# A change to a kernel

A Trainium2 kernel in Tile for eight cores. Each change is traced through the code before it is run; then its result is given, and at the end why.

## The inputs

From the reference program:

~~~python
kernel_name = 'mk_vit_tower_postln_d1_tok_img512_r4_b3beee'
~~~

The reference program's inputs, by name, type and shape, before any split over the cores:

~~~text
x: bfloat16 [128, 64, 64, 3]
L0_tok_conv_w: bfloat16 [16, 16, 15, 128]
L0_tok_conv_b: bfloat16 [128]
L0_tok_gamma: bfloat16 [128]
L0_tok_beta: bfloat16 [128]
L0_tok_dense_w: bfloat16 [128, 128]
L0_tok_dense_b: bfloat16 [128]
L0_attn_w_qkv: bfloat16 [384, 128]
L0_attn_w_o: bfloat16 [128, 128]
L0_ffn_Wr: bfloat16 [128, 4]
L0_ffn_br: bfloat16 [4]
L0_ffn_Wgate: bfloat16 [4, 128, 4]
L0_ffn_bgate: bfloat16 [4, 4]
L0_ffn_W1: bfloat16 [16, 128, 512]
L0_ffn_W3: bfloat16 [16, 128, 512]
L0_ffn_W2: bfloat16 [16, 512, 128]
~~~

## The kernel

This version passes the check below.

~~~python
from concourse import mybir
BF = mybir.dt.bfloat16
F16 = mybir.dt.float16
F32 = mybir.dt.float32
I32 = mybir.dt.int32
ALU = mybir.AluOpType
ACT = mybir.ActivationFunctionType
AX = mybir.AxisListType
def _tap(name, ap):
    pass
def input_shard_spec():
    return {"x": (("core_a", "core_b", "hbm"), None, None, None)}
def _compute(tc, ins, mine, sb, ps, done):
    nc = tc.nc
    V, S, G, T = nc.vector, nc.scalar, nc.gpsimd, nc.tensor
    def sbt(shape, dt, name):
        return sb.tile(shape, dt, name=name)
    x = ins["x"]
    cw4 = ins["L0_tok_conv_w"]
    cwh = cw4[:].rearrange("(h i) j s d -> h (i j) (s d)", h=2)
    X = sbt([128, 8 * 192], BF, "X")
    wt = sbt([128, 5, 2, 384], BF, "wt")
    wh = sbt([128, 2, 128], BF, "wh")
    Xr = sbt([128, 192], BF, "Xr")
    Xh = sbt([128, 4, 2, 64], BF, "Xh")
    warm = sbt([128, 128], BF, "warm")
    ident = sbt([128, 128], F32, "ident")
    tiny = sbt([128, 4], F32, "tiny")
    V.memset(ident[:], 1.0)
    V.memset(warm[:], 0.0)
    V.memset(wt[96:128, 3, 1, :], 0.0)
    V.memset(wt[0:32, 4, 0, :], 0.0)
    V.memset(wt[96:128, 1, :, :], 0.0)
    V.memset(wt[0:1, 2, :, :], 0.0)
    V.memset(wh[:], 0.0)
    V.memset(Xr[:], 0.0)
    V.memset(tiny[:], -0.5)
    nhalf = tiny[:, 0:1]
    V.memset(Xh[:], 0.0)
    V.memset(Xh[0:64, :, 0, 48:49], 1.0)
    def wide(n):
        return warm[:].unsqueeze(1).broadcast_to([128, n, 128])
    xh = x[:].rearrange("b (p h i) w c -> h (b p) (i w c)", p=4, h=2)
    xrow = x[:].rearrange("b i w c -> (b i) (w c)")
    def cslice(rows, cols):
        return cwh[:, rows, cols].rearrange("h p f -> p h f")
    nc.sync.dma_start(out=X[0:64, :], in_=xh[0])
    nc.scalar.dma_start(out=X[64:128, :], in_=xh[1])
    nc.sync.dma_start(out=wt[:, 0, :, :], in_=cslice(slice(0, 128), slice(0, 384)))
    nc.scalar.dma_start(out=wt[0:112, 3, :, :], in_=cslice(slice(16, 128), slice(1152, 1536)))
    nc.sync.dma_start(out=wt[16:128, 4, :, :], in_=cslice(slice(0, 112), slice(1536, 1920)))
    nc.scalar.dma_start(out=wt[0:112, 1, :, :], in_=cslice(slice(1, 113), slice(384, 768)))
    nc.sync.dma_start(out=wt[112:128, 3, 0, :], in_=cwh[1, 0:16, 1152:1536])
    nc.sync.dma_start(out=wt[0:16, 4, 1, :], in_=cwh[0, 112:128, 1536:1920])
    nc.sync.dma_start(out=wt[16:128, 2, :, :], in_=cslice(slice(15, 127), slice(768, 1152)))
    nc.sync.dma_start(out=wt[112:127, 1, :, :], in_=cslice(slice(113, 128), slice(384, 768)))
    nc.sync.dma_start(out=wt[1:16, 2, :, :], in_=cslice(slice(0, 15), slice(768, 1152)))
    qkvb = sbt([128, 3, 128], BF, "qkvb")
    nc.sync.dma_start(out=qkvb[:], in_=ins["L0_attn_w_qkv"][:].rearrange("(s o) i -> o s i", s=3))
    dwb = sbt([128, 128], BF, "dwb")
    nc.sync.dma_start(out=dwb[:], in_=ins["L0_tok_dense_w"][:])
    colb = sbt([128, 4], BF, "colb")
    for i, n in enumerate(("L0_tok_gamma", "L0_tok_beta", "L0_tok_dense_b")):
        nc.sync.dma_start(out=colb[:, i:i + 1], in_=ins[n][:].unsqueeze(1))
    wob = sbt([128, 128], BF, "wob")
    nc.sync.dma_start(out=wob[:], in_=ins["L0_attn_w_o"][:])
    wrb = sbt([128, 20], BF, "wrb")
    nc.sync.dma_start(out=wrb[:, 0:4], in_=ins["L0_ffn_Wr"][:])
    nc.sync.dma_start(out=wrb[:, 4:20].rearrange("d (g e) -> d g e", g=4), in_=ins["L0_ffn_Wgate"][:].rearrange("g d e -> d g e"))
    rbb = sbt([128, 20], BF, "rbb")
    nc.sync.dma_start(out=rbb[:, 0:4], in_=ins["L0_ffn_br"][:].unsqueeze(0).broadcast_to([128, 4]))
    nc.sync.dma_start(out=rbb[:, 4:20], in_=ins["L0_ffn_bgate"][:].rearrange("g e -> (g e)").unsqueeze(0).broadcast_to([128, 16]))
    w1 = sbt([128, 16, 512], BF, "w1")
    w3 = sbt([128, 16, 512], BF, "w3")
    w2 = sbt([128, 16, 512], BF, "w2")
    for q in range(4):
        e = slice(4 * q, 4 * q + 4)
        nc.sync.dma_start(out=w1[:, e, :], in_=ins["L0_ffn_W1"][e].rearrange("e p h -> p e h"))
        nc.sync.dma_start(out=w3[:, e, :], in_=ins["L0_ffn_W3"][e].rearrange("e p h -> p e h"))
        nc.sync.dma_start(out=w2[:, e, :], in_=ins["L0_ffn_W2"][e].rearrange("e (p k) d -> p e (k d)", k=4))
    S.activation(tiny[:, 1:2], tiny[:, 0:1], ACT.Exp)
    pi = sbt([128, 3], I32, "pi")
    G.iota(pi[:, 0:1], pattern=[[0, 1]], base=0, channel_multiplier=1)
    G.affine_select(out=ident[:], in_=ident[:], pattern=[[-1, 128]], compare_op=ALU.is_equal, fill=0.0, base=0, channel_multiplier=1)
    hm = sbt([128, 8, 16], F16, "hm")
    G.memset(hm[:], 1.0)
    G.affine_select(out=hm[:], in_=hm[:], pattern=[[-16, 8], [0, 16]], compare_op=ALU.is_ge, fill=0.0, base=0, channel_multiplier=1)
    G.affine_select(out=hm[:], in_=hm[:], pattern=[[16, 8], [0, 16]], compare_op=ALU.is_ge, fill=0.0, base=15, channel_multiplier=-1)
    nc.gpsimd.dma_start(out=Xr[1:64, :], in_=xrow[15:15 + 16 * 63:16, :])
    nc.gpsimd.dma_start(out=Xr[64:127, :], in_=xrow[16:16 + 16 * 63:16, :])
    for h in range(2):
        nc.gpsimd.dma_start(out=wh[64:112, h, :], in_=cw4[15 * h, :, 9 + 3 * h:12 + 3 * h, :])
    for h in range(2):
        nc.gpsimd.dma_start(out=wh[0:24, h, :], in_=cw4[h * 8:h * 8 + 8, 0, 3:6, :])
        nc.gpsimd.dma_start(out=wh[24:48, h, :], in_=cw4[h * 8:h * 8 + 8, 15, 6:9, :])
    nc.gpsimd.dma_start(out=wh[48:49, 0, :], in_=ins["L0_tok_conv_b"][:].unsqueeze(0))
    avg = sbt([128, 128], F32, "avg")
    G.memset(avg[:], 1.0 / 128)
    vx = sbt([128, 2, 2, 4, 96], F16, "vx")
    G.memset(vx[:], 0.0)
    hm32 = sbt([128, 8, 16], F32, "hm32")
    G.tensor_copy(hm32[:], hm[:])
    dq = sbt([128, 16], F32, "dq")
    def cols(ap):
        return ap.rearrange("p g (b r) -> p g b r", b=2)[:, :, :, 0:16]
    def win(ap, h):
        return ap[:, h // 2, 32 * (h % 2):32 * (h % 2) + 32]
    idb = sbt([128, 128], BF, "idb")
    V.tensor_copy(idb[:], ident[:])
    idh = sbt([128, 128], F16, "idh")
    pm = sbt([128, 4], F32, "pm")
    V.tensor_scalar(out=pi[:, 1:2], in0=pi[:, 0:1], scalar1=3, scalar2=None, op0=ALU.bitwise_and)
    V.tensor_scalar(out=pi[:, 2:3], in0=pi[:, 0:1], scalar1=15, scalar2=None, op0=ALU.bitwise_and)
    pf = sbt([128, 2], F32, "pf")
    V.tensor_copy(pf[:], pi[:, 1:3])
    V.tensor_scalar(out=pm[:, 0:1], in0=pf[:, 0:1], scalar1=0.5, scalar2=None, op0=ALU.is_gt)
    V.tensor_scalar(out=pm[:, 1:2], in0=pf[:, 0:1], scalar1=2.5, scalar2=None, op0=ALU.is_lt)
    V.tensor_scalar(out=pm[:, 2:3], in0=pf[:, 1:2], scalar1=14.5, scalar2=None, op0=ALU.is_lt)
    V.tensor_scalar(out=pm[:, 3:4], in0=pf[:, 1:2], scalar1=0.5, scalar2=None, op0=ALU.is_gt)
    wps = ps.tile([128, 512], F32, name="wps", tag="a")
    for _ in range(7):
        T.matmul(wps[:], warm[:], wide(4), start=True, stop=True)
    X4 = X[:].rearrange("p (i w c) -> p i w c", i=8, w=64)
    Xp = sbt([128, 4, 3, 128], BF, "Xp")
    for c in (0, 1, 2):
        dst = Xp[:, :, c, :].rearrange("p x (i j) -> p i x j", i=8)
        src = X4[:, :, :, c].rearrange("p i (x j) -> p i x j", x=4)
        (S.copy if c == 2 else V.tensor_copy)(dst, src)
    xT = sbt([128, 4, 2, 256], BF, "xT")
    def flip(c, bank, eng):
        xp = ps.tile([128, 4, 2, 64], BF, name="xp", tag=bank)
        for px in range(4):
            src = Xp[:, px, c, :] if c < 3 else Xh[:, px].rearrange("p a k -> p (a k)")
            T.transpose(xp[:, px].rearrange("k h b -> k (h b)"), src, idb[:])
        dst = xT[:, c].rearrange("k h (b x) -> k x h b", x=4)
        (V.tensor_copy if eng is V else S.copy)(dst, xp[:])
    flip(0, "e", V)
    flip(1, "f", S)
    flip(2, "g", V)
    V.tensor_copy(Xh[:, 1:4, 0, 0:24].rearrange("p x (i c) -> p x i c", c=3), X4[:, :, 15:63:16, :].rearrange("p i w c -> p w i c"))
    V.tensor_copy(Xh[:, 0:3, 0, 24:48].rearrange("p x (i c) -> p x i c", c=3), X4[:, :, 16:64:16, :].rearrange("p i w c -> p w i c"))
    for r in range(2):
        pr = slice(64 * r, 64 * r + 64)
        V.tensor_scalar(
            out=Xh[pr, :, 1, 0:48], in0=Xr[pr, :].rearrange("p (x k) -> p x k", x=4),
            scalar1=pm[pr, r:r + 1], scalar2=None, op0=ALU.mult)
    for s in (1, 2):
        V.tensor_scalar(out=wt[:, s], in0=wt[:, s], scalar1=pm[:, s + 1:s + 2], scalar2=None, op0=ALU.mult)
    V.tensor_copy(idh[:], ident[:])
    order = [(s, kt) for s in (0, 3, 4, 1, 2) for kt in range(6)]
    ys_ = [ps.tile([128, 128], F32, name="y", tag="ah"[t]) for t in range(2)]
    def conv():
        for n, (s, kt) in enumerate(order):
            if n % 6 == 0:
                for t in range(2):
                    for (s_, k_) in order[n:n + 6]:
                        T.matmul(ys_[t][:], xT[:, k_ // 2, k_ % 2, t * 128:t * 128 + 128], wt[:, s_, k_ % 2, (k_ // 2) * 128:(k_ // 2) * 128 + 128], start=(n == 0 and k_ == 0), stop=False)
                if n == 6:
                    flip(3, "e", S)
                    setup0()
        for t in range(2):
            for h in range(2):
                T.matmul(ys_[t][:], xT[:, 3, h, t * 128:t * 128 + 128], wh[:, h, :], start=False, stop=(h == 1))
        yield 0.15
        setup1()
        fill(4)
    col = sbt([128, 4], F32, "col")
    dw = sbt([128, 128], F32, "dw")
    voT = sbt([128, 2, 128], F32, "voT")
    wqm = sbt([128, 8, 128], BF, "wqm")
    A = sbt([128, 8, 128], BF, "A")
    wr = sbt([128, 20], F32, "wr")
    rb = sbt([128, 20], F32, "rb")
    wrc = sbt([128, 20], F32, "wrc")
    big = sbt([128, 2, 128], F32, "big")
    hmf = sbt([128, 8], F32, "hmf")
    def setup0():
        V.tensor_copy(hmf[:], hm[:, :, 0])
        V.tensor_reduce(out=dq[:], in_=ident[:].rearrange("p (h q) -> p q h", h=8), axis=AX.X, op=ALU.add)
        for h in range(8):
            if h % 2:
                S.activation(wqm[:, h, :], qkvb[:, 0, :], ACT.Copy, scale=hmf[:, h:h + 1])
            else:
                V.tensor_scalar(out=wqm[:, h, :], in0=qkvb[:, 0, :], scalar1=hmf[:, h:h + 1], scalar2=None, op0=ALU.mult)
        S.copy(dw[:], dwb[:])
        S.copy(col[:, 0:3], colb[:, 0:3])
    def setup1():
        for g in range(2):
            ap_ = ps.tile([128, 4, 128], F32, name="ap_", tag="eg"[g])
            for h in range(4):
                T.matmul(ap_[:, h, :], wqm[:, 4 * g + h, :], qkvb[:, 1, :], start=True, stop=True)
            S.copy(A[:, 4 * g:4 * g + 4, :], ap_[:])
        wtp = ps.tile([128, 2, 128], BF, name="wtp", tag="e")
        T.transpose(wtp[:, 0, :], qkvb[:, 2, :], idb[:])
        T.transpose(wtp[:, 1, :], wob[:], idb[:])
        S.copy(voT[:], wtp[:])
    def setup2():
        S.copy(wr[:], wrb[:])
        S.copy(rb[:], rbb[:])
        wmp = ps.tile([128, 20], F32, name="wmp", tag="h")
        T.matmul(wmp[:], avg[:], wr[:], start=True, stop=True)
        V.tensor_tensor(out=wrc[:], in0=wr[:], in1=wmp[:], op=ALU.subtract)
    def fill(n):
        idle = ps.tile([128, 512], F32, name="idle", tag="f")
        for _ in range(n):
            T.matmul(idle[:, 0:256], warm[:], wide(2), start=True, stop=True)
    def rstd(dst, mvt, eps):
        vv = sb.tile([128, 1], F32, name="vv", bufs=4)
        V.tensor_scalar(out=vv[:], in0=mvt[:, 1:2], scalar1=eps, scalar2=None, op0=ALU.add)
        G.tensor_tensor(out=dst, in0=vv[:], in1=nhalf, op=ALU.pow)
    h2h = sbt([128, 2, 128], F16, "h2h")
    h2T = sbt([128, 256], F16, "h2T")
    tw = sbt([128, 2, 16], F32, "tw")
    routed = set()
    begun = []
    def chain(t):
        def w(shape, name, dt=F32):
            return sb.tile([128] + shape, dt, name=name, bufs=2)
        banks = dict(zip(
            ("yp", "hp", "zp0", "zp1", "vp", "sc", "ptp", "rr", "rq", "cx", "lp", "h2p"),
            ("c", "b", "d", "c", "b", "d", "c", "b", "a", "c", "d", "c") if t == 0 else
            ("g", "h", "h", "g", "e", "h", "g", "f", "e", "g", "e", "g")))
        def pst(name, shape, dt=F32):
            return ps.tile([128] + shape, dt, name=name, tag=banks[name])
        ts = slice(t * 128, (t + 1) * 128)
        y = ys_[t]
        def stats(mvt, src):
            st = w([6], "st")
            V.bn_stats(out=st[:], in_=src)
            yield 0.25
            V.bn_aggr(out=mvt, in_=st[:])
            yield 0.2
        mv = w([2], "mv")
        rs = w([1], "rs")
        yield from stats(mv[:], y[:])
        rstd(rs[:], mv, 1e-3)
        yield 0.95
        yn = w([128], "yn")
        if t == 0:
            V.tensor_scalar(out=yn[:], in0=y[:], scalar1=mv[:, 0:1], scalar2=rs[:], op0=ALU.subtract, op1=ALU.mult)
        else:
            nb = w([1], "nb")
            V.scalar_tensor_tensor(out=nb[:], in0=mv[:, 0:1], scalar=-1.0, in1=rs[:], op0=ALU.mult, op1=ALU.mult)
            S.activation(yn[:], y[:], ACT.Identity, scale=rs[:], bias=nb[:])
        _tap("yn%d" % t, yn[:])
        yield 0.5
        yp = pst("yp", [128])
        T.transpose(yp[:], yn[:], ident[:])
        if t == 1:
            fill(2)
        yield 0.3
        yT = w([128], "yT")
        if t == 0:
            V.tensor_scalar(out=yT[:], in0=yp[:], scalar1=col[:, 0:1], scalar2=col[:, 1:2], op0=ALU.mult, op1=ALU.add)
        else:
            S.activation(yT[:], yp[:], ACT.Identity, scale=col[:, 0:1], bias=col[:, 1:2])
        yield 0.5
        hp = pst("hp", [128])
        T.matmul(hp[:], dw[:], yT[:], start=True, stop=True)
        yield 0.4
        hT = w([128], "hT")
        hTb = w([128], "hTb", BF)
        if t == 0:
            V.tensor_scalar(out=hTb[:], in0=hp[:], scalar1=col[:, 2:3], scalar2=None, op0=ALU.add)
            S.activation(hT[:], hp[:], ACT.Identity, bias=col[:, 2:3], scale=1.0)
        else:
            S.activation(hTb[:], hp[:], ACT.Identity, bias=col[:, 2:3], scale=1.0)
            V.tensor_scalar(out=hT[:], in0=hp[:], scalar1=col[:, 2:3], scalar2=None, op0=ALU.add)
            fill(1)
        _tap("hT%d" % t, hT[:])
        yield 0.4
        Zs = w([8, 8, 16], "Zs", BF)
        for g in range(2):
            zp = pst("zp%d" % g, [4, 8, 16])
            for h in range(4):
                T.matmul(zp[:, h].rearrange("p i q -> p (i q)"), A[:, 4 * g + h, :], hTb[:], start=True, stop=True)
            (V.tensor_copy if g else S.copy)(Zs[:, :, 4 * g:4 * g + 4, :].rearrange("p i h q -> p h i q"), zp[:])
            yield 0.3
        vp = pst("vp", [128])
        T.matmul(vp[:], hT[:], voT[:, 0, :], start=True, stop=True)
        yield 0.5
        vhi = cols(vx[:, t, 0])
        vlo = cols(vx[:, t, 1])
        vph = vp[:].rearrange("p (g b v) -> p g b v", g=4, b=2)
        sc = pst("sc", [8, 16])
        for i in range(8):
            T.matmul(sc[:, i, :], Zs[:, i].rearrange("p h q -> p (h q)"), hTb[:, i * 16:(i + 1) * 16], start=True, stop=True)
        S.copy(vhi, vph)
        if t == 1:
            fill(2)
        yield 0.3
        mx = w([8], "mx_")
        V.tensor_reduce(out=mx[:], in_=sc[:], axis=AX.X, op=ALU.max)
        yield 0.1
        V.tensor_tensor(out=vlo, in0=vph, in1=vhi, op=ALU.subtract)
        yield 0.2
        sm_ = w([8, 16], "sm_")
        V.tensor_tensor(out=sm_[:], in0=sc[:], in1=mx[:].unsqueeze(2).broadcast_to([128, 8, 16]), op=ALU.subtract)
        yield 0.3
        pe = w([8, 16], "pe", F16)
        S.activation(pe[:], sm_[:], ACT.Exp, scale=0.25)
        rr = pst("rr", [128])
        T.matmul(rr[:], hT[:], ident[:], start=True, stop=False, skip_group_check=True)
        rq = pst("rq", [128])
        T.matmul(rq[:], ident[:], hT[:], start=True, stop=False, skip_group_check=True)
        yield 0.3
        ptp = pst("ptp", [128], F16)
        T.transpose(ptp[:], pe[:].rearrange("p i k -> p (i k)"), idh[:])
        yield 0.05
        z = w([8], "z")
        V.tensor_reduce(out=z[:], in_=pe[:], axis=AX.X, op=ALU.add)
        yield 0.2
        pt = w([8, 16], "pt", F16)
        S.copy(pt[:], ptp[:].rearrange("p (h q) -> p h q", h=8))
        yield 0.35
        PT = w([8, 8, 16], "PT", F16)
        for g in range(2):
            V.tensor_tensor(
                out=PT[:, 4 * g:4 * g + 4], in0=pt[:, 4 * g:4 * g + 4, :].unsqueeze(2).broadcast_to([128, 4, 8, 16]),
                in1=hm[:].unsqueeze(1).broadcast_to([128, 4, 8, 16]), op=ALU.mult)
            yield 0.4
        rz = w([8], "rz")
        V.reciprocal(rz[:], z[:])
        yield 0.05
        Dz = w([8, 16], "Dz")
        V.tensor_tensor(
            out=Dz[:], in0=rz[:].unsqueeze(2).broadcast_to([128, 8, 16]), in1=dq[:].unsqueeze(1).broadcast_to([128, 8, 16]), op=ALU.mult)
        cx = pst("cx", [2, 128])
        for h in range(8):
            r = slice(32 * (h // 2), 32 * (h // 2) + 32)
            for k in range(2):
                T.matmul(cx[r, 0, :], win(vx[:, t, k], h), PT[:, h].rearrange("p i q -> p (i q)"), start=(h % 2 + k == 0), stop=(h % 2 + k == 2), skip_group_check=True, tile_position=(0, r.start))
        T.matmul(cx[:, 1, :], hm32[:].rearrange("p h q -> p (h q)"), Dz[:].rearrange("p i q -> p (i q)"), start=True, stop=True, skip_group_check=True)
        rzT = w([128], "rzT")
        S.copy(rzT[:], cx[:, 1, :])
        yield 0.7
        ct = w([128], "ct")
        V.tensor_tensor(out=ct[:], in0=cx[:, 0, :], in1=rzT[:], op=ALU.mult)
        yield 0.4
        T.matmul(rr[:], ct[:], voT[:, 1, :], start=False, stop=True, skip_group_check=True)
        T.matmul(rq[:], voT[:, 1, :], ct[:], start=False, stop=True, skip_group_check=True)
        if t == 1:
            setup2()
        yield 0.4
        mv2 = w([2], "mv2")
        rs2 = w([1], "rs2")
        rT = w([128], "rT")
        S.copy(rT[:], rq[:])
        if t == 1:
            S.activation(tiny[:, 2:3], tiny[:, 0:1], ACT.Silu)
        yield from stats(mv2[:], rr[:])
        rstd(rs2[:], mv2, 1e-5)
        lp = pst("lp", [20])
        T.matmul(lp[:], rT[:], wrc[:], start=True, stop=True)
        yield 0.95
        V.tensor_scalar(out=h2h[:, t, :], in0=rr[:], scalar1=mv2[:, 0:1], scalar2=rs2[:], op0=ALU.subtract, op1=ALU.mult)
        yield 0.35
        lg = w([5, 4], "lg")
        V.scalar_tensor_tensor(
            out=lg[:].rearrange("p g k -> p (g k)"), in0=lp[:], scalar=rs2[:], in1=rb[:], op0=ALU.mult, op1=ALU.add)
        _tap("lg%d" % t, lg[:].rearrange("p g k -> p (g k)"))
        h2p = pst("h2p", [128], F16)
        T.transpose(h2p[:], h2h[:, t, :], idh[:])
        S.copy(h2T[:, ts], h2p[:])
        yield 0.15
        if t == 0:
            ffn(now[0] + 0.1)
            begun.append(t)
        def b4(ap):
            return ap.unsqueeze(2).broadcast_to([128, 5, 4])
        if t == 1:
            yield 4.0
        m1 = w([5], "m1")
        V.tensor_reduce(out=m1[:], in_=lg[:], axis=AX.X, op=ALU.max)
        yield 0.2
        Ls = w([5, 4], "Ls")
        V.tensor_tensor(out=Ls[:], in0=lg[:], in1=b4(m1[:]), op=ALU.subtract)
        yield 0.2
        ee = w([5, 4], "ee")
        i1 = w([5, 4], "i1")
        V.tensor_scalar(out=i1[:], in0=Ls[:], scalar1=0.0, scalar2=None, op0=ALU.is_ge)
        th = w([5, 4], "th")
        S.activation(th[:], Ls[:], ACT.Tanh, scale=0.5)
        yield 0.3
        dn = w([5, 4], "dn")
        V.tensor_scalar(out=dn[:], in0=th[:], scalar1=-1.0, scalar2=1.0, op0=ALU.mult, op1=ALU.add)
        yield 0.2
        rdn = w([5, 4], "rdn")
        V.reciprocal(rdn[:], dn[:])
        yield 0.2
        V.scalar_tensor_tensor(out=ee[:], in0=th[:], scalar=1.0, in1=rdn[:], op0=ALU.add, op1=ALU.mult)
        yield 0.2
        e2 = w([5, 4], "e2")
        V.scalar_tensor_tensor(out=e2[:], in0=i1[:], scalar=-2.0, in1=ee[:], op0=ALU.mult, op1=ALU.add)
        sm = w([5], "sm")
        V.tensor_reduce(out=sm[:], in_=ee[:], axis=AX.X, op=ALU.add)
        yield 0.2
        m2 = w([5], "m2")
        V.tensor_reduce(out=m2[:], in_=e2[:], axis=AX.X, op=ALU.max)
        u = w([5], "u")
        V.tensor_scalar(out=u[:], in0=sm[:], scalar1=0.9, scalar2=-1.0, op0=ALU.mult, op1=ALU.add)
        q1 = w([5], "q1")
        V.tensor_scalar(out=q1[:], in0=sm[:], scalar1=1e-9, scalar2=1.0, op0=ALU.mult, op1=ALU.add)
        yield 0.2
        ac = w([5], "ac")
        V.tensor_tensor(out=ac[:], in0=u[:], in1=m2[:], op=ALU.is_ge)
        i2 = w([5, 4], "i2")
        V.tensor_tensor(out=i2[:], in0=e2[:], in1=b4(m2[:]), op=ALU.is_equal)
        yield 0.2
        m2a = w([5], "m2a")
        V.tensor_tensor(out=m2a[:], in0=ac[:], in1=m2[:], op=ALU.mult)
        yield 0.2
        den = w([5], "den")
        V.tensor_tensor(out=den[:], in0=m2a[:], in1=q1[:], op=ALU.add)
        a2 = w([5, 4], "a2")
        V.tensor_tensor(out=a2[:], in0=i2[:], in1=b4(m2a[:]), op=ALU.mult)
        yield 0.2
        rd = w([5], "rd")
        V.reciprocal(rd[:], den[:])
        a12 = w([5, 4], "a12")
        V.tensor_tensor(out=a12[:], in0=a2[:], in1=i1[:], op=ALU.add)
        yield 0.2
        aw = w([5, 4], "aw")
        V.tensor_tensor(out=aw[:], in0=a12[:], in1=b4(rd[:]), op=ALU.mult)
        yield 0.2
        V.scalar_tensor_tensor(
            out=tw[:, t, :].rearrange("p (g k) -> p g k", k=4), in0=aw[:, 1:5, :], scalar=0.5,
            in1=aw[:, 0, :].unsqueeze(2).broadcast_to([128, 4, 4]), op0=ALU.mult, op1=ALU.mult)
        routed.add(t)
        _tap("tw%d" % t, tw[:, t, :])
        yield 0.1
    def ffn(base):
        h1, h3, sg, gg, yp, yo = {}, {}, {}, {}, {}, {}
        late, ready = [], []
        def up1(n):
            t, e = divmod(n, 16)
            h1[n] = ps.tile([128, 4, 128], F32, name="h1", tag="ab"[n % 2])
            for k in range(4):
                T.matmul(h1[n][:, k, :], w1[:, e, k::4], h2T[:, t * 128:t * 128 + 128], start=True, stop=True)
        def silu(n):
            sg[n] = sb.tile([128, 4, 128], BF, name="sg", bufs=4)
            S.activation(sg[n][:], h1[n][:], ACT.Silu)
        def up3(n):
            t, e = divmod(n, 16)
            h3[n] = ps.tile([128, 4, 128], F32, name="h3", tag="cd"[n % 2])
            for k in range(4):
                T.matmul(h3[n][:, k, :], w3[:, e, k::4], h2T[:, t * 128:t * 128 + 128], start=True, stop=True)
        def gate(n):
            gg[n] = sb.tile([128, 4, 128], BF, name="gg", bufs=4)
            V.tensor_tensor(out=gg[n][:], in0=h3[n][:], in1=sg[n][:], op=ALU.mult)
        def down(n):
            e = n % 16
            yp[n] = ps.tile([128, 128], F32, name="yp2", tag="ef"[n % 2])
            for k in range(4):
                T.matmul(yp[n][:], gg[n][:, k, :], w2[:, e, k * 128:(k + 1) * 128], start=(k == 0), stop=(k == 3))
        def scale(n):
            t, e = divmod(n, 16)
            if e == 15:
                return
            yo[n] = sb.tile([128, 128], F16, name="yo", bufs=8)
            if t in routed:
                S.activation(yo[n][:], yp[n][:], ACT.Copy, scale=tw[:, t, e:e + 1])
            else:
                S.copy(yo[n][:], yp[n][:])
                late.append(n)
        def add(n):
            ready.append(n)
            while ready and ready[0] // 16 in routed:
                k = ready.pop(0)
                t, e = divmod(k, 16)
                if e == 15:
                    V.scalar_tensor_tensor(out=big[:, t, :], in0=yp[k][:], scalar=tw[:, t, 15:16], in1=big[:, t, :], op0=ALU.mult, op1=ALU.add)
                    start(last(t), 0.25)
                    return
                if k in late:
                    G.tensor_tensor(out=yo[k][:], in0=yo[k][:], in1=tw[:, t, e:e + 1].to_broadcast([128, 128]), op=ALU.mult)
                G.tensor_tensor(out=big[:, t, :], in0=h2h[:, t, :] if e == 0 else big[:, t, :], in1=yo[k][:], op=ALU.add)
        for n in range(32):
            for delay, step in ((0.0, up1), (0.45, silu), (0.85, up3), (1.3, gate), (2.45, down), (2.9, scale), (3.3, add)):
                at(base + 0.8 * n + delay, step, n)
    def last(t):
        st = sb.tile([128, 6], F32, name="st3", bufs=2)
        mv3 = sb.tile([128, 2], F32, name="mv3", bufs=2)
        rs3 = sb.tile([128, 1], F32, name="rs3", bufs=2)
        V.bn_stats(out=st[:], in_=big[:, t, :])
        yield 0.3
        V.bn_aggr(out=mv3[:], in_=st[:])
        yield 0.2
        rstd(rs3[:], mv3, 1e-5)
        yield 1.0
        V.tensor_scalar(out=mine[t][:], in0=big[:, t, :], scalar1=mv3[:, 0:1], scalar2=rs3[:], op0=ALU.subtract, op1=ALU.mult)
        done(t)
        yield 0.1
    queue = []
    def start(gen, delay):
        queue.append([now[0] + delay, len(queue), gen])
    def at(time, fn, *args):
        def once():
            fn(*args)
            yield 0.0
        queue.append([time, len(queue), once()])
    now = [0.0]
    start(conv(), 0.0)
    start(chain(0), 0.2)
    start(chain(1), 0.5)
    while queue:
        item = min(queue, key=lambda q: (q[0], q[1]))
        now[0] = item[0]
        try:
            item[0] += next(item[2])
        except StopIteration:
            queue.remove(item)
def kernel(tc, ins, outs):
    nc = tc.nc
    o = outs[0][:].rearrange("(r t b) k f -> t (b k) r f", r=8, t=2)
    with tc.sbuf_pool(name="sbuf", bufs=1) as sb, tc.psum_pool(name="psum", bufs=1) as ps:
        mine = [sb.tile([128, 128], BF, name="mine%d" % t) for t in range(2)]
        every = [sb.tile([128, 8, 128], BF, name="every%d" % t) for t in range(2)]
        def done(t):
            with tc.collective(replica_groups=[list(range(8))], shared_outs=[every[t][:]], sems=1) as cc:
                (recv,) = cc.sems
                cc.remote_dma_broadcast_einops(every[t][:], mine[t][:], remote_sem=recv, repeat="R p f -> S p R f")
                cc.wait_inc(recv, 16, acquire=[every[t][:]])
            nc.sync.dma_start(out=o[t], in_=every[t][:])
        with tc.manual_schedule(engines={mybir.EngineType.PE, mybir.EngineType.Activation, mybir.EngineType.DVE}):
            _compute(tc, ins, mine, sb, ps, done)
~~~

## The check

Each version is built for the chip and then run in the instruction-level simulator with its race detector on. The run must end, and the outputs must be finite and agree with the reference within bounds. A version can fail by a data race, a semaphore race, a deadlock, NaN or inf, wrong values, a read of memory that it has not written, or a refusal by the build. The simulator fills memory that was never written with NaN and refuses most reads of bytes that still belong to an earlier tile. Tile gives a tile its slot at its first write; tiles of one tag take their slots in the order in which the code first writes them, while other ready work may be reordered; a deadlock over slots is found when the kernel is built.

## Change 1, to the kernel above

~~~diff
--- before.py
+++ after.py
@@ -161,9 +161,6 @@
         for t in range(2):
             for h in range(2):
                 T.matmul(ys_[t][:], xT[:, 3, h, t * 128:t * 128 + 128], wh[:, h, :], start=False, stop=(h == 1))
-        yield 0.15
-        setup1()
-        fill(4)
     col = sbt([128, 4], F32, "col")
     dw = sbt([128, 128], F32, "dw")
     voT = sbt([128, 2, 128], F32, "voT")
@@ -194,14 +191,17 @@
         T.transpose(wtp[:, 0, :], qkvb[:, 2, :], idb[:])
         T.transpose(wtp[:, 1, :], wob[:], idb[:])
         S.copy(voT[:], wtp[:])
-    def setup2():
+    def wcopy():
         S.copy(wr[:], wrb[:])
         S.copy(rb[:], rbb[:])
+    def wcent():
         wmp = ps.tile([128, 20], F32, name="wmp", tag="h")
         T.matmul(wmp[:], avg[:], wr[:], start=True, stop=True)
         V.tensor_tensor(out=wrc[:], in0=wr[:], in1=wmp[:], op=ALU.subtract)
+    def preload():
+        S.activation(tiny[:, 2:3], tiny[:, 0:1], ACT.Silu)
     def fill(n):
-        idle = ps.tile([128, 512], F32, name="idle", tag="f")
+        idle = ps.tile([128, 256], F32, name="idle", tag="h" if "rr" in D[1] else "f")
         for _ in range(n):
             T.matmul(idle[:, 0:256], warm[:], wide(2), start=True, stop=True)
     def rstd(dst, mvt, eps):
@@ -213,222 +213,193 @@
     tw = sbt([128, 2, 16], F32, "tw")
     routed = set()
     begun = []
-    def chain(t):
-        def w(shape, name, dt=F32):
-            return sb.tile([128] + shape, dt, name=name, bufs=2)
-        banks = dict(zip(
-            ("yp", "hp", "zp0", "zp1", "vp", "sc", "ptp", "rr", "rq", "cx", "lp", "h2p"),
-            ("c", "b", "d", "c", "b", "d", "c", "b", "a", "c", "d", "c") if t == 0 else
-            ("g", "h", "h", "g", "e", "h", "g", "f", "e", "g", "e", "g")))
-        def pst(name, shape, dt=F32):
-            return ps.tile([128] + shape, dt, name=name, tag=banks[name])
-        ts = slice(t * 128, (t + 1) * 128)
-        y = ys_[t]
-        def stats(mvt, src):
-            st = w([6], "st")
-            V.bn_stats(out=st[:], in_=src)
-            yield 0.25
-            V.bn_aggr(out=mvt, in_=st[:])
-            yield 0.2
-        mv = w([2], "mv")
-        rs = w([1], "rs")
-        yield from stats(mv[:], y[:])
-        rstd(rs[:], mv, 1e-3)
-        yield 0.95
-        yn = w([128], "yn")
+    banks = [dict(zip(
+        ("y", "yp", "hp", "zp0", "zp1", "vp", "sc", "ptp", "rr", "rq", "cx", "lp", "h2p"), k))
+        for k in ("acbdcbdcbacdc", "hghhgehgfegeg")]
+    D = [{"y": ys_[t]} for t in range(2)]
+    def w(t, name, shape, dt=F32):
+        D[t][name] = sb.tile([128] + shape, dt, name=name, bufs=2)
+        return D[t][name][:]
+    def pw(t, name, shape, dt=F32):
+        D[t][name] = ps.tile([128] + shape, dt, name=name, tag=banks[t][name])
+        return D[t][name][:]
+    def stats(t, src, k):
+        V.bn_stats(out=w(t, "st" + k, [6]), in_=D[t][src][:])
+    def aggr(t, k, eps):
+        V.bn_aggr(out=w(t, "mv" + k, [2]), in_=D[t]["st" + k][:])
+        rstd(w(t, "rs" + k, [1]), D[t]["mv" + k], eps)
+    def norm1(t):
+        d = D[t]
+        mv, rs = d["mv1"], d["rs1"]
+        yn = w(t, "yn", [128])
         if t == 0:
-            V.tensor_scalar(out=yn[:], in0=y[:], scalar1=mv[:, 0:1], scalar2=rs[:], op0=ALU.subtract, op1=ALU.mult)
+            V.tensor_scalar(out=yn, in0=d["y"][:], scalar1=mv[:, 0:1], scalar2=rs[:], op0=ALU.subtract, op1=ALU.mult)
         else:
-            nb = w([1], "nb")
-            V.scalar_tensor_tensor(out=nb[:], in0=mv[:, 0:1], scalar=-1.0, in1=rs[:], op0=ALU.mult, op1=ALU.mult)
-            S.activation(yn[:], y[:], ACT.Identity, scale=rs[:], bias=nb[:])
-        _tap("yn%d" % t, yn[:])
-        yield 0.5
-        yp = pst("yp", [128])
-        T.transpose(yp[:], yn[:], ident[:])
-        if t == 1:
-            fill(2)
-        yield 0.3
-        yT = w([128], "yT")
+            V.scalar_tensor_tensor(out=w(t, "nb", [1]), in0=mv[:, 0:1], scalar=-1.0, in1=rs[:], op0=ALU.mult, op1=ALU.mult)
+            S.activation(yn, d["y"][:], ACT.Identity, scale=rs[:], bias=d["nb"][:])
+        _tap("yn%d" % t, yn)
+    def turn1(t):
+        T.transpose(pw(t, "yp", [128]), D[t]["yn"][:], ident[:])
+    def affine(t):
+        yT, yp = w(t, "yT", [128]), D[t]["yp"][:]
         if t == 0:
-            V.tensor_scalar(out=yT[:], in0=yp[:], scalar1=col[:, 0:1], scalar2=col[:, 1:2], op0=ALU.mult, op1=ALU.add)
+            V.tensor_scalar(out=yT, in0=yp, scalar1=col[:, 0:1], scalar2=col[:, 1:2], op0=ALU.mult, op1=ALU.add)
         else:
-            S.activation(yT[:], yp[:], ACT.Identity, scale=col[:, 0:1], bias=col[:, 1:2])
-        yield 0.5
-        hp = pst("hp", [128])
-        T.matmul(hp[:], dw[:], yT[:], start=True, stop=True)
-        yield 0.4
-        hT = w([128], "hT")
-        hTb = w([128], "hTb", BF)
+            S.activation(yT, yp, ACT.Identity, scale=col[:, 0:1], bias=col[:, 1:2])
+    def dense(t):
+        T.matmul(pw(t, "hp", [128]), dw[:], D[t]["yT"][:], start=True, stop=True)
+    def bias16(t):
+        hTb, hp = w(t, "hTb", [128], BF), D[t]["hp"][:]
         if t == 0:
-            V.tensor_scalar(out=hTb[:], in0=hp[:], scalar1=col[:, 2:3], scalar2=None, op0=ALU.add)
-            S.activation(hT[:], hp[:], ACT.Identity, bias=col[:, 2:3], scale=1.0)
+            V.tensor_scalar(out=hTb, in0=hp, scalar1=col[:, 2:3], scalar2=None, op0=ALU.add)
         else:
-            S.activation(hTb[:], hp[:], ACT.Identity, bias=col[:, 2:3], scale=1.0)
-            V.tensor_scalar(out=hT[:], in0=hp[:], scalar1=col[:, 2:3], scalar2=None, op0=ALU.add)
-            fill(1)
-        _tap("hT%d" % t, hT[:])
-        yield 0.4
-        Zs = w([8, 8, 16], "Zs", BF)
-        for g in range(2):
-            zp = pst("zp%d" % g, [4, 8, 16])
-            for h in range(4):
-                T.matmul(zp[:, h].rearrange("p i q -> p (i q)"), A[:, 4 * g + h, :], hTb[:], start=True, stop=True)
-            (V.tensor_copy if g else S.copy)(Zs[:, :, 4 * g:4 * g + 4, :].rearrange("p i h q -> p h i q"), zp[:])
-            yield 0.3
-        vp = pst("vp", [128])
-        T.matmul(vp[:], hT[:], voT[:, 0, :], start=True, stop=True)
-        yield 0.5
-        vhi = cols(vx[:, t, 0])
-        vlo = cols(vx[:, t, 1])
-        vph = vp[:].rearrange("p (g b v) -> p g b v", g=4, b=2)
-        sc = pst("sc", [8, 16])
+            S.activation(hTb, hp, ACT.Identity, bias=col[:, 2:3], scale=1.0)
+    def bias32(t):
+        S.activation(w(t, "hT", [128]), D[t]["hp"][:], ACT.Identity, bias=col[:, 2:3], scale=1.0)
+        _tap("hT%d" % t, D[t]["hT"][:])
+    def zmm(t, g):
+        zp = pw(t, "zp%d" % g, [4, 8, 16])
+        for h in range(4):
+            T.matmul(zp[:, h].rearrange("p i q -> p (i q)"), A[:, 4 * g + h, :], D[t]["hTb"][:], start=True, stop=True)
+    def zcopy(t, g):
+        Zs = w(t, "Zs", [8, 8, 16], BF) if g == 0 else D[t]["Zs"][:]
+        (V.tensor_copy if g else S.copy)(Zs[:, :, 4 * g:4 * g + 4, :].rearrange("p i h q -> p h i q"), D[t]["zp%d" % g][:])
+    def scores(t):
+        sc = pw(t, "sc", [8, 16])
         for i in range(8):
-            T.matmul(sc[:, i, :], Zs[:, i].rearrange("p h q -> p (h q)"), hTb[:, i * 16:(i + 1) * 16], start=True, stop=True)
-        S.copy(vhi, vph)
-        if t == 1:
-            fill(2)
-        yield 0.3
-        mx = w([8], "mx_")
-        V.tensor_reduce(out=mx[:], in_=sc[:], axis=AX.X, op=ALU.max)
-        yield 0.1
-        V.tensor_tensor(out=vlo, in0=vph, in1=vhi, op=ALU.subtract)
-        yield 0.2
-        sm_ = w([8, 16], "sm_")
-        V.tensor_tensor(out=sm_[:], in0=sc[:], in1=mx[:].unsqueeze(2).broadcast_to([128, 8, 16]), op=ALU.subtract)
-        yield 0.3
-        pe = w([8, 16], "pe", F16)
-        S.activation(pe[:], sm_[:], ACT.Exp, scale=0.25)
-        rr = pst("rr", [128])
-        T.matmul(rr[:], hT[:], ident[:], start=True, stop=False, skip_group_check=True)
-        rq = pst("rq", [128])
-        T.matmul(rq[:], ident[:], hT[:], start=True, stop=False, skip_group_check=True)
-        yield 0.3
-        ptp = pst("ptp", [128], F16)
-        T.transpose(ptp[:], pe[:].rearrange("p i k -> p (i k)"), idh[:])
-        yield 0.05
-        z = w([8], "z")
-        V.tensor_reduce(out=z[:], in_=pe[:], axis=AX.X, op=ALU.add)
-        yield 0.2
-        pt = w([8, 16], "pt", F16)
-        S.copy(pt[:], ptp[:].rearrange("p (h q) -> p h q", h=8))
-        yield 0.35
-        PT = w([8, 8, 16], "PT", F16)
-        for g in range(2):
-            V.tensor_tensor(
-                out=PT[:, 4 * g:4 * g + 4], in0=pt[:, 4 * g:4 * g + 4, :].unsqueeze(2).broadcast_to([128, 4, 8, 16]),
-                in1=hm[:].unsqueeze(1).broadcast_to([128, 4, 8, 16]), op=ALU.mult)
-            yield 0.4
-        rz = w([8], "rz")
-        V.reciprocal(rz[:], z[:])
-        yield 0.05
-        Dz = w([8, 16], "Dz")
+            T.matmul(sc[:, i, :], D[t]["Zs"][:, i].rearrange("p h q -> p (h q)"), D[t]["hTb"][:, i * 16:(i + 1) * 16], start=True, stop=True)
+    def values(t):
+        T.matmul(pw(t, "vp", [128]), D[t]["hT"][:], voT[:, 0, :], start=True, stop=True)
+    def vsplit(t, k):
+        vph = D[t]["vp"][:].rearrange("p (g b v) -> p g b v", g=4, b=2)
+        if k == 0:
+            S.copy(cols(vx[:, t, 0]), vph)
+        else:
+            V.tensor_tensor(out=cols(vx[:, t, 1]), in0=vph, in1=cols(vx[:, t, 0]), op=ALU.subtract)
+    def rowmax(t):
+        V.tensor_reduce(out=w(t, "mx", [8]), in_=D[t]["sc"][:], axis=AX.X, op=ALU.max)
+    def submax(t):
+        V.tensor_tensor(out=w(t, "sm_", [8, 16]), in0=D[t]["sc"][:], in1=D[t]["mx"][:].unsqueeze(2).broadcast_to([128, 8, 16]), op=ALU.subtract)
+    def expo(t):
+        S.activation(w(t, "pe", [8, 16], F16), D[t]["sm_"][:], ACT.Exp, scale=0.25)
+    def turn2(t):
+        T.transpose(pw(t, "ptp", [128], F16), D[t]["pe"][:].rearrange("p i k -> p (i k)"), idh[:])
+    def ptcopy(t):
+        S.copy(w(t, "pt", [8, 16], F16), D[t]["ptp"][:].rearrange("p (h q) -> p h q", h=8))
+    def resid(t, k):
+        if k == 0:
+            T.matmul(pw(t, "rr", [128]), D[t]["hT"][:], ident[:], start=True, stop=False, skip_group_check=True)
+        else:
+            T.matmul(pw(t, "rq", [128]), ident[:], D[t]["hT"][:], start=True, stop=False, skip_group_check=True)
+    def zsum(t):
+        V.tensor_reduce(out=w(t, "z", [8]), in_=D[t]["pe"][:], axis=AX.X, op=ALU.add)
+    def zinv(t):
+        V.reciprocal(w(t, "rz", [8]), D[t]["z"][:])
+        G.tensor_tensor(
+            out=w(t, "Dz", [8, 16]), in0=D[t]["rz"][:].unsqueeze(2).broadcast_to([128, 8, 16]),
+            in1=dq[:].unsqueeze(1).broadcast_to([128, 8, 16]), op=ALU.mult)
+    def spread(t, g):
+        PT = w(t, "PT", [8, 8, 16], F16) if g == 0 else D[t]["PT"][:]
         V.tensor_tensor(
-            out=Dz[:], in0=rz[:].unsqueeze(2).broadcast_to([128, 8, 16]), in1=dq[:].unsqueeze(1).broadcast_to([128, 8, 16]), op=ALU.mult)
-        cx = pst("cx", [2, 128])
-        for h in range(8):
+            out=PT[:, 4 * g:4 * g + 4], in0=D[t]["pt"][:, 4 * g:4 * g + 4, :].unsqueeze(2).broadcast_to([128, 4, 8, 16]),
+            in1=hm[:].unsqueeze(1).broadcast_to([128, 4, 8, 16]), op=ALU.mult)
+    def mix(t, g):
+        cx = pw(t, "cx", [2, 128]) if g == 0 else D[t]["cx"][:]
+        for h in range(4 * g, 4 * g + 4):
             r = slice(32 * (h // 2), 32 * (h // 2) + 32)
             for k in range(2):
-                T.matmul(cx[r, 0, :], win(vx[:, t, k], h), PT[:, h].rearrange("p i q -> p (i q)"), start=(h % 2 + k == 0), stop=(h % 2 + k == 2), skip_group_check=True, tile_position=(0, r.start))
-        T.matmul(cx[:, 1, :], hm32[:].rearrange("p h q -> p (h q)"), Dz[:].rearrange("p i q -> p (i q)"), start=True, stop=True, skip_group_check=True)
-        rzT = w([128], "rzT")
-        S.copy(rzT[:], cx[:, 1, :])
-        yield 0.7
-        ct = w([128], "ct")
-        V.tensor_tensor(out=ct[:], in0=cx[:, 0, :], in1=rzT[:], op=ALU.mult)
-        yield 0.4
-        T.matmul(rr[:], ct[:], voT[:, 1, :], start=False, stop=True, skip_group_check=True)
-        T.matmul(rq[:], voT[:, 1, :], ct[:], start=False, stop=True, skip_group_check=True)
-        if t == 1:
-            setup2()
-        yield 0.4
-        mv2 = w([2], "mv2")
-        rs2 = w([1], "rs2")
-        rT = w([128], "rT")
-        S.copy(rT[:], rq[:])
-        if t == 1:
-            S.activation(tiny[:, 2:3], tiny[:, 0:1], ACT.Silu)
-        yield from stats(mv2[:], rr[:])
-        rstd(rs2[:], mv2, 1e-5)
-        lp = pst("lp", [20])
-        T.matmul(lp[:], rT[:], wrc[:], start=True, stop=True)
-        yield 0.95
-        V.tensor_scalar(out=h2h[:, t, :], in0=rr[:], scalar1=mv2[:, 0:1], scalar2=rs2[:], op0=ALU.subtract, op1=ALU.mult)
-        yield 0.35
-        lg = w([5, 4], "lg")
-        V.scalar_tensor_tensor(
-            out=lg[:].rearrange("p g k -> p (g k)"), in0=lp[:], scalar=rs2[:], in1=rb[:], op0=ALU.mult, op1=ALU.add)
-        _tap("lg%d" % t, lg[:].rearrange("p g k -> p (g k)"))
-        h2p = pst("h2p", [128], F16)
-        T.transpose(h2p[:], h2h[:, t, :], idh[:])
-        S.copy(h2T[:, ts], h2p[:])
-        yield 0.15
-        if t == 0:
-            ffn(now[0] + 0.1)
-            begun.append(t)
+                T.matmul(cx[r, 0, :], win(vx[:, t, k], h), D[t]["PT"][:, h].rearrange("p i q -> p (i q)"), start=(h % 2 + k == 0), stop=(h % 2 + k == 2), skip_group_check=True, tile_position=(0, r.start))
+    def zmat(t):
+        T.matmul(D[t]["cx"][:, 1, :], hm32[:].rearrange("p h q -> p (h q)"), D[t]["Dz"][:].rearrange("p i q -> p (i q)"), start=True, stop=True, skip_group_check=True)
+    def zcol(t):
+        S.copy(w(t, "rzT", [128]), D[t]["cx"][:, 1, :])
+    def ctx(t):
+        V.tensor_tensor(out=w(t, "ct", [128]), in0=D[t]["cx"][:, 0, :], in1=D[t]["rzT"][:], op=ALU.mult)
+    def outp(t, k):
+        if k == 0:
+            T.matmul(D[t]["rr"][:], D[t]["ct"][:], voT[:, 1, :], start=False, stop=True, skip_group_check=True)
+        else:
+            T.matmul(D[t]["rq"][:], voT[:, 1, :], D[t]["ct"][:], start=False, stop=True, skip_group_check=True)
+    def rcopy(t):
+        S.copy(w(t, "rT", [128]), D[t]["rq"][:])
+    def logit(t):
+        T.matmul(pw(t, "lp", [20]), D[t]["rT"][:], wrc[:], start=True, stop=True)
+    def norm2(t):
+        V.tensor_scalar(out=h2h[:, t, :], in0=D[t]["rr"][:], scalar1=D[t]["mv2"][:, 0:1], scalar2=D[t]["rs2"][:], op0=ALU.subtract, op1=ALU.mult)
+    def turn3(t):
+        T.transpose(pw(t, "h2p", [128], F16), h2h[:, t, :], idh[:])
+        S.copy(h2T[:, t * 128:t * 128 + 128], D[t]["h2p"][:])
+    def route(t):
+        def n(name, shape=(5, 4)):
+            return sb.tile([128] + list(shape), F32, name=name, bufs=2)
         def b4(ap):
             return ap.unsqueeze(2).broadcast_to([128, 5, 4])
-        if t == 1:
-            yield 4.0
-        m1 = w([5], "m1")
+        lg = n("lg")
+        V.scalar_tensor_tensor(
+            out=lg[:].rearrange("p g k -> p (g k)"), in0=D[t]["lp"][:], scalar=D[t]["rs2"][:], in1=rb[:], op0=ALU.mult, op1=ALU.add)
+        _tap("lg%d" % t, lg[:].rearrange("p g k -> p (g k)"))
+        yield
+        m1 = n("m1", (5,))
         V.tensor_reduce(out=m1[:], in_=lg[:], axis=AX.X, op=ALU.max)
-        yield 0.2
-        Ls = w([5, 4], "Ls")
+        yield
+        Ls = n("Ls")
         V.tensor_tensor(out=Ls[:], in0=lg[:], in1=b4(m1[:]), op=ALU.subtract)
-        yield 0.2
-        ee = w([5, 4], "ee")
-        i1 = w([5, 4], "i1")
+        th = n("th")
+        S.activation(th[:], Ls[:], ACT.Tanh, scale=0.5)
+        yield
+        i1 = n("i1")
         V.tensor_scalar(out=i1[:], in0=Ls[:], scalar1=0.0, scalar2=None, op0=ALU.is_ge)
-        th = w([5, 4], "th")
-        S.activation(th[:], Ls[:], ACT.Tanh, scale=0.5)
-        yield 0.3
-        dn = w([5, 4], "dn")
+        yield
+        dn = n("dn")
         V.tensor_scalar(out=dn[:], in0=th[:], scalar1=-1.0, scalar2=1.0, op0=ALU.mult, op1=ALU.add)
-        yield 0.2
-        rdn = w([5, 4], "rdn")
+        yield
+        rdn = n("rdn")
         V.reciprocal(rdn[:], dn[:])
-        yield 0.2
+        yield
+        ee = n("ee")
         V.scalar_tensor_tensor(out=ee[:], in0=th[:], scalar=1.0, in1=rdn[:], op0=ALU.add, op1=ALU.mult)
-        yield 0.2
-        e2 = w([5, 4], "e2")
+        yield
+        e2 = n("e2")
         V.scalar_tensor_tensor(out=e2[:], in0=i1[:], scalar=-2.0, in1=ee[:], op0=ALU.mult, op1=ALU.add)
-        sm = w([5], "sm")
+        sm = n("sm", (5,))
         V.tensor_reduce(out=sm[:], in_=ee[:], axis=AX.X, op=ALU.add)
-        yield 0.2
-        m2 = w([5], "m2")
+        yield
+        m2 = n("m2", (5,))
         V.tensor_reduce(out=m2[:], in_=e2[:], axis=AX.X, op=ALU.max)
-        u = w([5], "u")
+        u = n("u", (5,))
         V.tensor_scalar(out=u[:], in0=sm[:], scalar1=0.9, scalar2=-1.0, op0=ALU.mult, op1=ALU.add)
-        q1 = w([5], "q1")
+        q1 = n("q1", (5,))
         V.tensor_scalar(out=q1[:], in0=sm[:], scalar1=1e-9, scalar2=1.0, op0=ALU.mult, op1=ALU.add)
-        yield 0.2
-        ac = w([5], "ac")
+        yield
+        ac = n("ac", (5,))
         V.tensor_tensor(out=ac[:], in0=u[:], in1=m2[:], op=ALU.is_ge)
-        i2 = w([5, 4], "i2")
+        i2 = n("i2")
         V.tensor_tensor(out=i2[:], in0=e2[:], in1=b4(m2[:]), op=ALU.is_equal)
-        yield 0.2
-        m2a = w([5], "m2a")
+        yield
+        m2a = n("m2a", (5,))
         V.tensor_tensor(out=m2a[:], in0=ac[:], in1=m2[:], op=ALU.mult)
-        yield 0.2
-        den = w([5], "den")
+        yield
+        den = n("den", (5,))
         V.tensor_tensor(out=den[:], in0=m2a[:], in1=q1[:], op=ALU.add)
-        a2 = w([5, 4], "a2")
+        a2 = n("a2")
         V.tensor_tensor(out=a2[:], in0=i2[:], in1=b4(m2a[:]), op=ALU.mult)
-        yield 0.2
-        rd = w([5], "rd")
+        yield
+        rd = n("rd", (5,))
         V.reciprocal(rd[:], den[:])
-        a12 = w([5, 4], "a12")
+        a12 = n("a12")
         V.tensor_tensor(out=a12[:], in0=a2[:], in1=i1[:], op=ALU.add)
-        yield 0.2
-        aw = w([5, 4], "aw")
+        yield
+        aw = n("aw")
         V.tensor_tensor(out=aw[:], in0=a12[:], in1=b4(rd[:]), op=ALU.mult)
-        yield 0.2
+        yield
         V.scalar_tensor_tensor(
             out=tw[:, t, :].rearrange("p (g k) -> p g k", k=4), in0=aw[:, 1:5, :], scalar=0.5,
             in1=aw[:, 0, :].unsqueeze(2).broadcast_to([128, 4, 4]), op0=ALU.mult, op1=ALU.mult)
         routed.add(t)
         _tap("tw%d" % t, tw[:, t, :])
-        yield 0.1
+    def paced(gen, gap):
+        for _ in gen:
+            yield gap
     def ffn(base):
         h1, h3, sg, gg, yp, yo = {}, {}, {}, {}, {}, {}
         late, ready = [], []
@@ -455,7 +426,7 @@
                 T.matmul(yp[n][:], gg[n][:, k, :], w2[:, e, k * 128:(k + 1) * 128], start=(k == 0), stop=(k == 3))
         def scale(n):
             t, e = divmod(n, 16)
-            if e == 15:
+            if e > 12:
                 return
             yo[n] = sb.tile([128, 128], F16, name="yo", bufs=8)
             if t in routed:
@@ -468,10 +439,11 @@
             while ready and ready[0] // 16 in routed:
                 k = ready.pop(0)
                 t, e = divmod(k, 16)
-                if e == 15:
-                    V.scalar_tensor_tensor(out=big[:, t, :], in0=yp[k][:], scalar=tw[:, t, 15:16], in1=big[:, t, :], op0=ALU.mult, op1=ALU.add)
-                    start(last(t), 0.25)
-                    return
+                if e > 12:
+                    V.scalar_tensor_tensor(out=big[:, t, :], in0=yp[k][:], scalar=tw[:, t, e:e + 1], in1=big[:, t, :], op0=ALU.mult, op1=ALU.add)
+                    if e == 15:
+                        start(last(t), 0.25)
+                    continue
                 if k in late:
                     G.tensor_tensor(out=yo[k][:], in0=yo[k][:], in1=tw[:, t, e:e + 1].to_broadcast([128, 128]), op=ALU.mult)
                 G.tensor_tensor(out=big[:, t, :], in0=h2h[:, t, :] if e == 0 else big[:, t, :], in1=yo[k][:], op=ALU.add)
@@ -500,9 +472,27 @@
             yield 0.0
         queue.append([time, len(queue), once()])
     now = [0.0]
-    start(conv(), 0.0)
-    start(chain(0), 0.2)
-    start(chain(1), 0.5)
+    def run(*steps):
+        for fn, *args in steps:
+            fn(*args)
+    conv()
+    run((stats, 0, "y", "1"), (setup1,), (aggr, 0, "1", 1e-3), (stats, 1, "y", "1"), (aggr, 1, "1", 1e-3), (fill, 3),
+        (norm1, 0), (norm1, 1), (turn1, 0), (affine, 0), (fill, 1), (turn1, 1), (affine, 1), (wcopy,),
+        (dense, 0), (bias16, 0), (dense, 1), (bias16, 1),
+        (zmm, 0, 0), (zmm, 0, 1), (zcopy, 0, 0), (zcopy, 0, 1), (bias32, 0), (zmm, 1, 0), (zmm, 1, 1), (zcopy, 1, 0), (zcopy, 1, 1),
+        (scores, 0), (rowmax, 0), (values, 0), (vsplit, 0, 0), (bias32, 1), (submax, 0), (expo, 0), (vsplit, 0, 1),
+        (scores, 1), (rowmax, 1), (values, 1), (turn2, 0), (ptcopy, 0), (submax, 1), (expo, 1), (vsplit, 1, 0),
+        (zsum, 0), (zinv, 0), (resid, 0, 0), (spread, 0, 0), (turn2, 1), (ptcopy, 1), (spread, 0, 1), (vsplit, 1, 1),
+        (resid, 0, 1), (resid, 1, 0), (resid, 1, 1), (zsum, 1), (zinv, 1), (spread, 1, 0),
+        (mix, 0, 0), (mix, 0, 1), (zmat, 0), (zcol, 0), (spread, 1, 1), (ctx, 0), (mix, 1, 0), (mix, 1, 1), (zmat, 1), (zcol, 1),
+        (outp, 0, 0), (stats, 0, "rr", "2"), (outp, 0, 1), (rcopy, 0), (ctx, 1), (outp, 1, 0), (outp, 1, 1), (aggr, 0, "2", 1e-5), (wcent,),
+        (stats, 1, "rr", "2"), (aggr, 1, "2", 1e-5), (rcopy, 1), (preload,), (fill, 4), (logit, 0), (fill, 1),
+        (norm2, 0), (logit, 1), (turn3, 0))
+    ffn(0.1)
+    start(paced(route(0), 0.2), 0.0)
+    start(paced(route(1), 0.2), 0.1)
+    at(0.5, norm2, 1)
+    at(2.0, turn3, 1)
     while queue:
         item = min(queue, key=lambda q: (q[0], q[1]))
         now[0] = item[0]
~~~

### Trace

1. The diff, hunk by hunk.
 - `conv()` loses `yield 0.15`, `setup1()` and `fill(4)`.
 - `setup2` splits into `wcopy` and `wcent` (tag `h`), and `preload` takes over the Silu table warm-up.
 - `fill` now uses a [128, 256] F32 tile, on tag `"h" if "rr" in D[1] else "f"`.
 - The generator `chain(t)` becomes step functions that share `D[t]`. The tag strings are now `"acbdcbdcbacdc"` and `"hghhgehgfegeg"`, with `y` as an extra first key. `Dz` moves to GpSimd. `bias16` and `bias32` split the two reads of `hp`.
 - `route(t)` becomes a generator of its own, wrapped in `paced`.
 - In `ffn`, `scale` and `add` treat e = 13, 14, 15 alike (`e > 12`), and `return` becomes `continue`.
 - The driver becomes `conv()`, then one `run(...)` list, then `ffn(0.1)`, two `route` starts, `norm2` at 0.5 and `turn3` at 2.0.

2. Is `conv()` still called correctly? With its only `yield` removed it is a plain function, so `conv()` executes its body. Inside, `flip(3, "e", S)` and `setup0()` are defined by the time of the call. `fill` reads `D`, which is assigned before `run`. `paced` ends normally, and the queue loop catches StopIteration. This closes on the lines that define each name.

3. New operands. `zinv` runs `G.tensor_tensor` on `rz`, `dq` and `Dz`, all F32 tiles in SBUF. The Trainium skill's PSUM page bars GpSimd from PSUM, and none of these is there. `dq` is written by `setup0` before this. `w(...)` returns an AP and stores the tile, so `mv[:, 0:1]` in `norm1` indexes a tile. `st1`, `mv1` and `rs1` carry names distinct from `st2`, `mv2` and `rs2`, with two buffers for t = 0, 1. No operand fault here.

4. Tags by key, counted out. The keys are y, yp, hp, zp0, zp1, vp, sc, ptp, rr, rq, cx, lp, h2p.
 - Row 0: a, c, b, d, c, b, d, c, b, a, c, d, c.
 - Row 1: h, g, h, h, g, e, h, g, f, e, g, e, g.
 The letters equal the former assignment, with `y` on `"ah"[t]`. The pool is `tc.psum_pool(name="psum", bufs=1)`, so each letter is one slot. A tile may take its slot only after every access to the previous tile of that letter. What changed is therefore the order of accesses, and each letter must be replayed in the new `run` order.

5. Letters of chain 0.
 - `b`: `hp` is written by `(dense, 0)` and read by `(bias16, 0)` and `(bias32, 0)`. Then `vp` comes at `(values, 0)`, after `bias32`, and its last read `(vsplit, 0, 1)` precedes `rr` at `(resid, 0, 0)`.
 - `c`: `yp` is read by `(affine, 0)` before `(zmm, 0, 1)` writes `zp1`. `zcopy 0 1` precedes `turn2 0`, `ptcopy 0` precedes `mix 0 0`, and `ctx 0` precedes `turn3 0`.
 - `d`: `zp0` is copied before `scores 0`, and `submax 0` precedes `logit 0`.
 - `a`: `norm1 0` precedes `resid 0 1`, which writes `rq`.
 All are in order.

6. Letter `h` of chain 1 holds `y`, `hp`, `zp0` and `sc`.
 - `y` is last read by `(norm1, 1)`, before `(dense, 1)` writes `hp`. That is in order.
 - `hp` has two readers: `(bias16, 1)`, which is `S.activation(hTb, hp, ...)`, and `(bias32, 1)`, which is `S.activation(w(t, "hT", [128]), D[t]["hp"][:], ...)`.
 - The list reads `(dense, 1), (bias16, 1), ... (bias32, 0), (zmm, 1, 0), (zmm, 1, 1), (zcopy, 1, 0), (zcopy, 1, 1), (scores, 0), (rowmax, 0), (values, 0), (vsplit, 0, 0), (bias32, 1)`.
 - So `(zmm, 1, 0)` runs `zp = pw(t, "zp0", ...)` on tag `h` and writes it while `hp` of chain 1 still has a reader to come.
 Question: can that reader run first?

7. The test of that question.
 - The first matmul of `zmm(1, 0)`, on PE, needs the slot `h`, so it waits for `hp` to be released. The release needs `bias32(1)` on Activation.
 - Activation is among the engines in `tc.manual_schedule(engines={PE, Activation, DVE})`, so its instructions keep the written order. The Trainium skill's TensorE page also lists ScalarE as strict FIFO.
 - Ahead of `bias32(1)` on that engine stands `zcopy(1, 0)`. With g = 0 the expression `(V.tensor_copy if g else S.copy)` picks `S.copy`, and it reads `D[t]["zp0"]`, which the same `zmm(1, 0)` must write.
 - The cycle is: `zmm(1,0)` waits for `bias32(1)`, which stands behind `zcopy(1,0)`, which waits for `zmm(1,0)`.
 - A second cycle passes through `vsplit(0, 0)`. This `S.copy` also stands before `bias32(1)` and needs `values(0)`, which PE issues after `zmm(1, 0)`.

8. Could a slack elsewhere break it? A second slot for `h` would, but `bufs=1` and the eight letters `a` to `h` each take at least one bank of the eight per partition. A different letter for `zp0` would, but index 3 of `"hghhgehgfegeg"` is `h`, the same as index 2. In the former code both readers of `hp` (`hTb`, then `hT` by `V.tensor_scalar`) were written before the `zp` loop, so the sharing was sound there.

9. Remaining letters of chain 1.
 - `g`: `ap_`, `yp`, `zp1`, `ptp`, `cx`, `h2p`, each read before the next write.
 - `e`: `wtp` is copied before `values 1`; `vsplit 1 1` precedes `resid 1 1`, which writes `rq`; `rcopy 1` precedes `logit 1`.
 - `f`: each `idle` is write-only and precedes `rr` at `(resid, 1, 0)`. After that `fill` moves to `h`, behind `sc` and `wmp`, whose readers `submax 1` and the subtract in `wcent` come earlier.
 None of these adds a cycle.

10. `ffn` under the new clock. `up1(0)` takes `a` at 0.1, after `rcopy 0`. `up3(1)` takes `d` at 0.1 + 0.8 + 0.85 = 1.75, after `route(0)` reads `lp` at 0.0. `down(0)` takes `e` at 2.55, after `route(1)` reads `lp` at 0.1. `down(1)` takes `f` at 3.35, after `norm2(1)` at 0.5. For e = 13, `add` comes 3.3 after the expert's start, and the next `down` on the same letter comes at 1.6 + 2.45 = 4.05, so `yp` is read in time. This part closes.

11. Weighing. One fault was found. It sits in the fixed instruction order of two in-order engines and one single-buffer tag, so no timing avoids it. A deadlock over slots is found when the kernel is built, before any value could be compared. The forecast is a deadlock on tag `h`, between `zmm(1, 0)` and the late `bias32(1)`.

Verdict before the run: it deadlocks (chance of passing: 3 in 100).

### Result

The version deadlocked.

~~~text
concourse.bass_interp.DeadlockException: Deadlock detected!
Tile zp0_415 (needed by I-416, InstMatmult from kernel.py::263) is waiting for a slot of tag 'h' of pool 'psum' (bufs=1); all of that tag's slots are held by hp_396.
If the tiles on a line above must be live at the same time, raise bufs= for their tag or give some of them another tag.
Core 0, ins I-417, InstMatmult from kernel.py::263 deadlocked waiting for instruction I-416, InstMatmult from kernel.py::263 to start in instruction I-417
Core 0, ins I-418, InstMatmult from kernel.py::263 deadlocked waiting for instruction I-417, InstMatmult from kernel.py::263 to start in instruction I-418
Core 0, ins I-423, InstMatmult from kernel.py::263 deadlocked waiting for instruction I-422, InstMatmult from kernels/tile_own_a
~~~

## Trying a fix

Step 7 found this fault: zp0_415, needed by I-416, is the tile of `zmm(1, 0)`, and hp_396, the holder of tag 'h' (bufs=1), awaits `(bias32, 1)`. The repair must issue that last read before `(zmm, 1, 0)`; step 8 leaves no spare bank.

~~~diff
--- before.py
+++ after.py
@@ -480,6 +480,6 @@
         (norm1, 0), (norm1, 1), (turn1, 0), (affine, 0), (fill, 1), (turn1, 1), (affine, 1), (wcopy,),
         (dense, 0), (bias16, 0), (dense, 1), (bias16, 1),
-        (zmm, 0, 0), (zmm, 0, 1), (zcopy, 0, 0), (zcopy, 0, 1), (bias32, 0), (zmm, 1, 0), (zmm, 1, 1), (zcopy, 1, 0), (zcopy, 1, 1),
-        (scores, 0), (rowmax, 0), (values, 0), (vsplit, 0, 0), (bias32, 1), (submax, 0), (expo, 0), (vsplit, 0, 1),
+        (zmm, 0, 0), (zmm, 0, 1), (zcopy, 0, 0), (zcopy, 0, 1), (bias32, 0), (bias32, 1), (zmm, 1, 0), (zmm, 1, 1), (zcopy, 1, 0), (zcopy, 1, 1),
+        (scores, 0), (rowmax, 0), (values, 0), (vsplit, 0, 0), (submax, 0), (expo, 0), (vsplit, 0, 1),
         (scores, 1), (rowmax, 1), (values, 1), (turn2, 0), (ptcopy, 0), (submax, 1), (expo, 1), (vsplit, 1, 0),
         (zsum, 0), (zinv, 0), (resid, 0, 0), (spread, 0, 0), (turn2, 1), (ptcopy, 1), (spread, 0, 1), (vsplit, 1, 1),
~~~

`(bias32, 1)` then needs only `hp`, already written by `(dense, 1)`, and nothing ahead of it needs `zmm(1, 0)`. Replaying all eight letters puts every last read before the next first write. `hT` has two buffers, so writing it earlier costs no space. The remaining risk is a second fault that the deadlock hid in the rewritten steps, such as a wrong value; the dependencies replayed show none. Chance of passing: 92 in 100.

The patched version passed the check.

The run confirms that the two-line move cures the fault for the check; the patched version was not run on a chip. It gives up the late place of `bias32(1)`, now ahead of `zcopy(1, 0)` on Activation. "The repair must issue that last read before" is too strong: by the code, chain 1's `hp` could use tag `f`, idle between the second `fill` and `rr`, keeping the late read. No run tested that.

## Why change 1 failed

The deciding rule, one slot per tag kept until the last access to its tile, comes from the message and the code; under `tc.manual_schedule` a reader on a listed engine cannot overtake what is written before it on that engine. Before the change, chain 1 wrote both readers of `hp`, for `hTb` and `hT`, before the `zp` loop, so the same sharing of `h` was safe.

On a chip. The build stops while the instructions are being ordered, so no program exists and nothing reaches a chip.

The trace in hindsight. The forecast was right. Steps 6 and 7 decided it, naming the pair that the message prints and closing the cycle.

Step 9 holds. Its line on `f` speaks of the `idle` tiles on that letter, which come from `(fill, 3)` and the first `(fill, 1)` and precede `rr` at `(resid, 1, 0)`. The later `(fill, 4)` and `(fill, 1)` put theirs on `h`, as the step's next sentence says.

The pass of the patched version bears out steps 5, 9 and 10: no other letter closes a cycle, and `ffn` under its new clock finds its slots. No step rested on left-out lines.

To carry over. When a generator's steps are flattened into one hand-ordered list on in-order engines, replay each single-buffer tag and find every reader of the old tile, including a second reader split off into its own step. Listing them all, and every write of the old tile, before the first write of the next tile of that tag is enough. A reader listed later closes a cycle when it, or something ahead of it on its engine, depends on that write or on an instruction that stands behind that write on the writer's engine.
